# A change to a kernel

A Trainium2 kernel in raw Bass for eight cores. Each change is traced through the code before it is run; then its result is given, and at the end why.

## The inputs

From the reference program:

~~~python
kernel_name = 'mk_sandwich_d1_jaxref_2048_ee11a4'
def setup_inputs(seed: int = 0):
    np.random.seed(seed)
    _w = jnp.asarray
    def _L0_attn_setup():
        import jax, jax.numpy as jnp
        import numpy as np
        B, T, C = (4, 4096, 2048)
        def _scan_op(a, bb):
            g_i, v_i = a
            g_j, v_j = bb
            return (g_j * g_i, g_j * v_i + v_j)
        key = jax.random.key(seed)
        k1, k2 = jax.random.split(key)
        x = jax.random.normal(k1, (B, T, C), dtype=jnp.float32)
        W = jax.random.normal(k2, (2 * C, C), dtype=jnp.float32) * (1.0 / np.sqrt(C))
        b = jnp.zeros((2 * C,), dtype=jnp.float32)
        return {'x': x, 'W': W, 'b': b}
    _L0_attn_in = _L0_attn_setup()
    def _L0_ffn_setup():
        import jax, jax.numpy as jnp
        import numpy as np
        B, S, D, H = (8, 4096, 2048, 5120)
        def ternarize_weight(w):
            abs_mean = jnp.maximum(jnp.mean(jnp.abs(w)), 1e-05)
            thr = 0.7 * abs_mean
            one = jnp.ones((), dtype=w.dtype)
            q = jnp.where(w > thr, one, jnp.where(w < -thr, -one, jnp.zeros((), dtype=w.dtype)))
            return w + jax.lax.stop_gradient(q * abs_mean - w)
        key = jax.random.key(seed)
        k1, k2, k3 = jax.random.split(key, 3)
        x = jax.random.normal(k1, (B, S, D), dtype=jnp.float32)
        w_fc = jax.random.normal(k2, (H, D), dtype=jnp.float32) / np.sqrt(D).astype(np.float32)
        w_proj = jax.random.normal(k3, (D, H), dtype=jnp.float32) / np.sqrt(H).astype(np.float32)
        return {'x': x, 'w_fc': w_fc, 'w_proj': w_proj}
    _L0_ffn_in = _L0_ffn_setup()
    _d = {
        "L0_attn_x": _L0_attn_in["x"],
        "L0_attn_W": _L0_attn_in["W"],
        "L0_attn_b": _L0_attn_in["b"],
        "L0_ffn_w_fc": _L0_ffn_in["w_fc"],
        "L0_ffn_w_proj": _L0_ffn_in["w_proj"],
    }
    _x0 = _d["L0_attn_x"]
    _d["L0_attn_x"] = jax.random.normal(jax.random.fold_in(jax.random.key(seed), 1), (16, 2048, 2048), dtype=_x0.dtype)
    del _x0
    return _d
~~~

## The kernel

This version passes the check below. Parts that the changes do not touch are left out, as marked.

~~~python
import collections
import contextlib
import numpy as np
import concourse.bass as bass
import concourse.mybir as mybir
from concourse.bass_utils import run_bass_kernel_spmd
F32 = mybir.dt.float32
BF16 = mybir.dt.bfloat16
FP8 = mybir.dt.float8e4
AF = mybir.ActivationFunctionType
ALU = mybir.AluOpType
AX = mybir.AxisListType
T, C, D, H = 4096, 2048, 4096, 5120
SEQ = 2048
EPS = 1e-5
P = 128
KC = C // P
NP = C // P
CHA = 256
NA = T // CHA
TA = CHA // P
CHF = 512
NF = T // CHF
TF = CHF // P
HT = H // P
NCB = C // 512
HG = 2
NW = 5
NST = 4
NPC = 5
HH = HT // 2
NS = 14
NZ = 7
QDT = FP8
NX = 4
NHT = 21
AHEAD = 9
K2, T2 = KC // 2, CHF // 2
NPR = T // P // 2
NW_IN = NP * 4
BELOW = 1.0 - 2.0 ** -24
class Passed:
    def __init__(self, e):
        self.e, self.at = e, {}
    def wait_ge(self, sem, value):
        if self.at.get(sem.name, 0) < value:
            self.at[sem.name] = value
            self.e.wait_ge(sem, value)
class Work:
    def __init__(self):
        self.order, self.nth, self.count = [], {}, collections.Counter()
    def do(self, what, *at):
        self.count[what] += 1
        self.nth[(what, *at)] = self.count[what]
        self.order.append((what, *at))
    def mark(self, what, *at):
        self.count[what] += 1
        self.nth[(what, *at)] = self.count[what]
    def __call__(self, what, *at):
        return self.nth[(what, *at)]
    def has(self, what, *at):
        return (what, *at) in self.nth
PRODUCTS = (
# ... lines 64 to 69 left out
    (6, (((2, 2), "add", 1),)),
)
SEVEN = (
    (5, ((1, 2), (1, 1)), (), ()),
    (2, ((2, 1), (2, 2)), (), ()),
    (3, (), (((1, 2), "add"), ((2, 2), "rsub")), ((1, 2),)),
    (1, (), (((1, 1), "rsub"), ((2, 2), "add")), ()),
    (7, (), (((1, 1), "add"),), ()),
    (4, (), (((1, 1), "add"), ((2, 1), "add")), ((1, 1), (2, 1))),
    (6, (), (((2, 2), "sub"),), ((2, 2),)),
)
ROW_SUMS = {5: (11, 12, ALU.add), 7: (12, 22, ALU.subtract), 2: (21, 22, ALU.add), 6: (21, 11, ALU.subtract),
            1: (11, 22, ALU.add)}
def hidden_at(k, j):
    n = k * NP + j
    return NHT + n if n < NX else (n - NX) % NHT
def plan():
    w = Work()
    do, mark = w.do, w.mark
    ring, size = [0], [4]
    last = {}
    w.bank, w.bank_before = {}, {}
    def take_bank(*u):
        n = ring[0] % size[0]
        ring[0] += 1
        w.bank[u], w.bank_before[u] = n, last.get(n)
        last[n] = u
# ... lines 97 to 109 left out
    def w_load():
        for n in range(NW_IN):
            if n + NW - 1 < NW_IN and n:
                do("w_in", n + NW - 1)
            do("w_cast", n)
            if n % 2:
                yield
    phase, half = [""], [False]
    slabs = [0]
    def slab_ahead(n, of):
        while slabs[0] < of + min(n + 3, 2 * HT):
            do("slab_in", slabs[0])
            slabs[0] += 1
    def abs_pass(s):
        phase[0] = "abs"
        for n in range(2 * HT):
            slab_ahead(n, s * 320 // 2)
            do("abs", s, n)
            yield
    def mean_abs(s):
        do("mean_sum", s)
        yield
        yield
        yield
        take_bank("mean_mm", s)
        do("mean_mm", s)
        yield
        do("mean_thr", s)
# ... lines 138 to 140 left out
        phase[0] = "tern"
# ... lines 142 to 156 left out
        phase[0] = "tern"
# ... lines 158 to 173 left out
    def gemm1(k, j):
        take_bank("gemm1", k, j)
        do("gemm1", k, j)
    def trans(k, tt, pairs):
        for j in pairs:
            do("trans", k, tt, j)
    def back_do(k, parts):
        for p in parts.split():
            what = {"x": "res_in", "s": "stats2", "t": "join", "q": "stats3", "n": "norm3"}[p[0]]
            do(what, k, int(p[1]))
            if what == "join":
                for b in range(4, 8):
                    last[b] = ("join", k, int(p[1]))
    BACK = {3: "s0", 4: "t0", 5: "q0", 7: "s1 n0", 8: "x1", 11: "t1", 12: "q1", 14: "n1"}
    def back_slot(k, j):
        if j < 3:
            trans(k, 0, [12 + j])
        back_do(k, BACK.get(j, ""))
    def back_late(k, j):
        if j == 2:
            trans(k, 0, [15])
        if j == 5:
            trans(k, 1, range(NP))
# ... lines 197 to 199 left out
    def take_z(*u):
        i = nz[0] % NZ
        nz[0] += 1
        w.z[u], w.z_before[u] = i, z_last.get(i)
        z_last[i] = u
    def take_hst(*u):
        i = nhst[0] % NST
        nhst[0] += 1
        w.hst[u] = i
        mark("hst%d" % i, *u)
        return i
    def fc(q, ht):
        take_bank("fc", q, ht)
        take_z("fc", q, ht)
        if ht % HG == 0:
            take_hst("fc", q, ht)
        mark("fin", "fc", q, ht)
        do("fc", q, ht)
        if ht % HG:
            do("h_store", "fc", q, ht - 1)
    def seven(q, g):
        take_hst("seven", q, g, 1)
        take_hst("seven", q, g, 2)
        done = {1: 0, 2: 0}
        for m, puts, adds, ends in SEVEN:
            take_bank("seven", q, g, m)
            for rc in puts:
                take_z("seven", q, g, rc)
                mark("put", q, g, rc)
            for rc, _ in adds:
                mark("add", q, g, rc, m)
            for rc in ends:
                mark("fin", "seven", q, g, rc)
            do("seven", q, g, m)
            for r, _ in ends:
                done[r] += 1
                if done[r] == 2:
                    do("h_store", "seven", q, g, r)
            yield
    def chunk_stored(q):
        w.stored[q] = {i: w.count["hst%d" % i] for i in range(NST)}
    w.slot, w.slot_after, slot_free = {}, {}, []
    w.sums, nsum = {}, [0]
    w.y_before, y_last = {}, {}
    def a_in(p, r, c):
        i, after = slot_free.pop(0)
        w.slot[p, r, c], w.slot_after[p, r, c] = i, after
        mark("slot%d" % i, p, r, c)
        do("a_in", p, r, c)
    def a_sum(p, m):
        w.sums[p, m] = nsum[0]
        nsum[0] += 1
        do("a_sum", p, m)
    def prod(p, m):
        for c in range(2):
            take_bank("prod", p, m, c)
            mark("prod_mm", p, m, c)
            for (r, h), how, end in dict(PRODUCTS)[m]:
                u = ("y_set" if how == "set" else "y_add", p, r, h, c, m)
                mark(*u)
                w.y_before[u] = y_last.get((r, h, c))
                y_last[r, h, c] = u
                if end:
                    mark("y_stat", p, r, h, c)
        do("prod", p, m)
# ... lines 265 to 294 left out
    def step(g, n=1):
        for _ in range(n):
            if next(g, "end") == "end":
                return
    def drain(g):
        for _ in g:
            pass
# ... lines 302 to 306 left out
    WL = w_load()
# ... lines 308 to 316 left out
    ROWS = rows()
# ... lines 318 to 343 left out
    PREP = prep_fc()
    for k in range(2, NA):
        end = k == NA - 1
# ... lines 347 to 378 left out
    def prep_two(rate):
        owed[0] += rate
        while owed[0] >= 1.0:
            owed[0] -= 1.0
            step(PREP2)
        if half[0]:
            step(PREP2)
    for ht in range(HT):
        if ht < NP:
            back_slot(NA - 1, ht)
        if ht in (15, 21, 27, 33):
# ... lines 390 to 399 left out
    chunk_stored(0)
    size[0], ring[0] = 8, 0
    plain = list(range(NS, HH)) + list(range(HH + NS, HT))
    FIRST = 2
    for q in range(1, NF):
        end = q == NF - 1
        if end:
            drain(PREP2)
        do("t_make", q)
        if q == 1:
            for g in range(HT - 30, NS):
                do("wx_place", g)
        for ht in plain[:FIRST]:
            fc(q, ht)
        for g in range(0, NS, 2):
            for n, _ in enumerate(seven(q, g)):
                if not end and n < 6:
                    prep_two(0.34 if phase[0] == "abs" else 0.28)
        if end:
            slot_free += [(i, [("seven", q, NS - 2, 6)]) for i in range(3)]
            a_in(0, 1, 1)
            do("w7_in", 3)
            a_in(0, 2, 2)
            a_in(0, 1, 2)
            for m in (1, 5, 7):
                do("w7_in", m)
        for n, ht in enumerate(plain[FIRST:]):
            if not end:
                if n == 0:
                    for tt in range(TF):
                        do("x3_in", q + 1, tt)
                if n < 8:
                    prep_two(1.6 if phase[0] == "abs" else 0.97)
            elif n == 6:
                do("w7_in", 4)
            fc(q, ht)
        chunk_stored(q)
# ... lines 437 to 444 left out
def build_program():
    nc = bass.Bass("TRN2", target_bir_lowering=False)
    x_d = nc.dram_tensor("x", [T // P, P, C], F32, kind="ExternalInput").ap()
    w_d = nc.dram_tensor("W", [NP, 2, 2, P, 8 * P], F32, kind="ExternalInput").ap()
    bT_d = nc.dram_tensor("bT", [P, D // P], F32, kind="ExternalInput").ap()
    wfc_d = nc.dram_tensor("wfc", [HT, 2, P, 8 * P], F32, kind="ExternalInput").ap()
    wpj_d = nc.dram_tensor("wpj", [2, HH, 2, P, 2 * 512], F32, kind="ExternalInput").ap()
    id32_d = nc.dram_tensor("id32", [P, P], F32, kind="ExternalInput").ap()
    out_d = nc.dram_tensor("out", [T // P, P, C], F32, kind="ExternalOutput").ap()
    x1_d = nc.dram_tensor("x1_s", [T // P, P, C], F32).ap()
    qfc_d = nc.dram_tensor("qfc_s", [HT, P, KC * P], QDT).ap()
    xh_d = nc.dram_tensor("xh_s", [T // P, P, C], BF16).ap()
    w7_d = nc.dram_tensor("w7_s", [7, P, 2, HH, 512], QDT).ap()
    h_d = nc.dram_tensor("h_s", [T // P, P, HT * P], BF16).ap()
    est = contextlib.ExitStack()
    sem = lambda n: est.enter_context(nc.semaphore(n))
    sems = lambda n, k: [sem(f"{n}{i}") for i in range(k)]
    with est:
        def sb(stack, n, s, d):
            return stack.enter_context(nc.sbuf_tensor(n, s, d))
# ... lines 465 to 467 left out
        def columns(name, names, w):
            t = sb(est, name, [P, w * len(names)], F32)
            return {n: t[:, w * i:w * i + w] for i, n in enumerate(names)}
# ... lines 471 to 498 left out
        cf = contextlib.ExitStack()
        wx1 = sb(cf, "wx1", [P, 4, 3, 1024], QDT)
        sb(cf, "gap2", [P, 12 * 1024], FP8)
        hst_b = [sb(cf, f"hst_b{i}", [P, TF, HG, P], BF16) for i in range(NST)]
        wx2 = sb(cf, "wx2", [P, 1, 3, 1024], QDT)
        cf.close()
        sb(est, "below", [P, 39 * 1024], FP8)
        psA = [est.enter_context(nc.psum_tensor(f"psA{i}", [P, 512], F32)) for i in range(4)]
        psB = est.enter_context(nc.psum_tensor("psB", [P, 2048], F32))
        banks = [t[:, :] for t in psA] + [psB[:, i * 512:(i + 1) * 512] for i in range(4)]
# ... lines 509 to 518 left out
        rf = contextlib.ExitStack()
        xn1T0 = sb(rf, "xn1T0", [P, KC, CHF], BF16)
        zb = [sb(rf, f"zb{i}", [P, CHF], F32) for i in range(NZ)]
        wq = sb(rf, "wq", [P, HT, KC * P], QDT)
        xn1T1 = sb(rf, "xn1T1", [P, KC, CHF], BF16)
        q4 = [sb(rf, f"q4_{i}", [P, 4, 512], QDT) for i in range(2)]
        q5 = [sb(rf, f"q5_{i}", [P, 5, 512], QDT) for i in range(2)]
        tx = sb(rf, "tx", [P, KC // 2, CHF // 2], BF16)
        wx0 = sb(rf, "wx0", [P, 9, 3, 1024], QDT)
        rf.close()
        xn1T = [xn1T0, xn1T1]
        wx = [t[:, g] for t, n in ((wx0, 9), (wx1, 4), (wx2, 1)) for g in range(n)]
        rh = contextlib.ExitStack()
        sb(rh, "gap3", [P, 126 * 1024], FP8)
        hst_a = [sb(rh, f"hst_a{i}", [P, TF, HG, P], BF16) for i in range(NST)]
# ... lines 534 to 551 left out
        d_const, d_xin, d_xs, d_xh = sem("d_const"), sem("d_xin"), sem("d_xs"), sem("d_xh")
        d_w, d_slab, d_turn, d_turn1 = sems("d_w", NW), sems("d_slab", 3), sems("d_turn", 2), sem("d_turn_row1")
        d_xr, d_x1, d_q, d_wq = sems("d_xr", 2), sems("d_x1", 2), sems("d_q", 3), sems("d_wq", 10)
        d_x3, d_hs, d_q7, d_w7 = sems("d_x3", 2), sems("d_hs", NST), sems("d_q7", 2), sems("d_w7", 7)
        d_pc, d_xb, d_out = sems("d_pc", NPC), sems("d_xb", 2), sems("d_out", 2)
        s_gemm1, s_trans, s_mean_mm, s_fc, s_seven, s_prod = map(sem, (
            "s_gemm1", "s_trans", "s_mean_mm", "s_fc", "s_seven", "s_prod"))
# ... lines 559 to 565 left out
        s_fin, s_put, s_add, s_wx_make, s_wx_place, s_xsum = map(sem, (
            "s_fin", "s_put", "s_add", "s_wx_make", "s_wx_place", "s_xsum"))
        s_a_sum, s_y_set, s_y_add, s_y_stat, s_stats4, s_rs4, s_shift4, s_out = map(sem, (
            "s_a_sum", "s_y_set", "s_y_add", "s_y_stat", "s_stats4", "s_rs4", "s_shift4", "s_out"))
        w = plan()
        LAST_SEVEN = ("seven", NF - 1, NS - 2, 6)
        DONE_W = 2 * NP
        def cast_sem(n):
            return (s_wgate, s_wvalue)[n // 2 % 2], n // 4 * 2 + n % 2 + 1
        def xin_nth(n):
            return n if n else 1
        def turn_nth(n):
            return sum((m // 2 - n // 2) % 2 == 0 for m in range(n + 1) if m != 1)
        def xr_nth(k, tt):
            return TA * k + tt if k else 1
        def rows_buf(k, tt):
            return (xr2, 1) if (k, tt) == (0, 1) else (xr, 0)
        def slab_of(m):
            return (NW_IN + m) % 3
        def x3_landed(q):
            return 16 * TF * (q // 2 + 1)
        def operand(q, m):
            x, o = xn1T[q % 2], xn1T[(q + 1) % 2]
            quarter = lambda t, r, c: t[:, (r - 1) * K2:r * K2, (c - 1) * T2:c * T2]
            return {3: quarter(o, 1, 1), 1: quarter(o, 1, 2), 7: quarter(o, 2, 1), 4: quarter(o, 2, 2),
                    6: tx[:, :, :], 5: quarter(x, 2, 2), 2: quarter(x, 1, 1)}[m]
        X_SUMS = ((3, (1, 2), (2, 2), ALU.subtract), (1, (1, 1), (2, 2), ALU.add), (7, (2, 1), (2, 2), ALU.add),
                  (4, (2, 1), (1, 1), ALU.subtract), (6, (1, 1), (1, 2), ALU.add))
        XSUM_NTH = {m: n + 1 for n, (m, _, _, _) in enumerate(X_SUMS)}
        def wq_of(g, r, c):
            return wq[:, g + HH * (r - 1), (c - 1) * K2 * P:c * K2 * P]
        def fc_weight(g, m, ct):
            c = slice(ct * P, (ct + 1) * P)
            if m in (1, 5, 2):
                return wx[g][:, {1: 0, 5: 1, 2: 2}[m], c]
            return wq_of(g, *{3: (1, 1), 4: (2, 2), 7: (1, 2), 6: (2, 1)}[m])[:, c]
        def hidden(k, j, a, b):
            i = hidden_at(k, j)
            return hTr[:, i, a:b] if i < NHT else hTx[:, i - NHT, a:b]
        def hst_of(q, i):
            return (hst_b if q else hst_a)[i]
        def y_at(r, h, c):
            return y[r - 1][:, ((h - 1) * 2 + c) * 512:((h - 1) * 2 + c + 1) * 512]
        def rows_of(p, rc):
            return pc[w.slot[p, rc // 10, rc % 10]]
        def rows_landed(p, rc):
            i = w.slot[p, rc // 10, rc % 10]
            return d_pc[i], 16 * w("slot%d" % i, p, rc // 10, rc % 10)
        def pj_half(n):
            return q4[(n // 2) % 2][:, 2 * (n % 2):2 * (n % 2) + 2, :].rearrange("p a n -> p (a n)")
        with nc.Block() as block:
            @block.sync
            def _(e):
                p = Passed(e)
                for what, *at in w.order:
# ... lines 621 to 684 left out
                    elif what == "x3_in":
                        q, tt = at
                        n = q * TF + tt
                        p.wait_ge(d_xh, 16 * w("norm3", n // TA, n % TA))
                        if q < 2:
                            p.wait_ge(s_gemm1, w("gemm1", NA - 1, (1, NP - 1)[q]))
                        else:
                            p.wait_ge(s_seven, w("seven", q - 1, NS - 2, 6))
                        e.dma_start(out=xn1T[q % 2][:, :, tt * P:(tt + 1) * P], in_=xh_d[n],
                                    transpose=True).then_inc(d_x3[q % 2], 16)
                    elif what == "w7_in":
                        m, = at
                        p.wait_ge(s_seven, w(*LAST_SEVEN))
                        if m in (4, 2, 6):
                            p.wait_ge(s_fc, w("fc", NF - 1, HH - 1 if m == 4 else HT - 1))
                        if m == 6:
                            p.wait_ge(s_fin, 2 * w.count["fin"])
                        p.wait_ge(d_q7[0], 16 * HT)
                        p.wait_ge(d_q7[1], 16 * HT)
# ... lines 704 to 739 left out
            def _(e):
                p = Passed(e)
                def bank_empty(*u):
                    if w.bank_before[u] is None:
                        return
                    what, *at = w.bank_before[u]
                    if what == "gemm1":
                        p.wait_ge(s_gates, 2 * w("scan", *at))
                    elif what == "mean_mm":
                        p.wait_ge(s_mean_thr, 3 * at[0] + 1)
                    elif what == "join":
                        p.wait_ge(s_join, 2 * w("join", *at))
                    elif what == "fc":
                        p.wait_ge(s_fin, 2 * w("fin", "fc", *at) - 1)
                    elif what == "seven":
                        q, g, m = at
                        puts, adds = next((a, b) for n, a, b, _ in SEVEN if n == m)
                        if adds:
                            p.wait_ge(s_add, w("add", q, g, adds[-1][0], m))
                        else:
                            p.wait_ge(s_put, w("put", q, g, puts[-1]))
                    elif what == "prod":
                        a, m, c = at
                        (r, h), how, _ = dict(PRODUCTS)[m][-1]
                        if how == "set":
                            p.wait_ge(s_y_set, w("y_set", a, r, h, c, m))
                        else:
                            p.wait_ge(s_y_add, w("y_add", a, r, h, c, m))
                for what, *at in w.order:
# ... lines 769 to 796 left out
                    elif what == "fc":
# ... lines 798 to 800 left out
                        p.wait_ge(d_wq[ht // 4], 16)
                        p.wait_ge(d_x3[q % 2], x3_landed(q))
                        for ct in range(KC):
                            mm = e.matmul(bank, wq[:, ht, ct * P:(ct + 1) * P], xn1T[q % 2][:, ct, :],
                                          start=(ct == 0), stop=(ct == KC - 1))
                        mm.then_inc(s_fc, 1)
                    elif what == "seven":
                        q, g, m = at
                        bank = banks[w.bank["seven", q, g, m]]
                        bank_empty("seven", q, g, m)
                        if m in XSUM_NTH:
                            p.wait_ge(s_xsum, 5 * (q - 1) + XSUM_NTH[m])
                        p.wait_ge(s_wx_place, 2 * w("wx_place", g + 1))
                        for s in range(2):
                            for ct in range(K2):
                                mm = e.matmul(bank[:, s * T2:(s + 1) * T2], fc_weight(g + s, m, ct),
                                              operand(q, m)[:, ct, :], start=(ct == 0), stop=(ct == K2 - 1))
                        mm.then_inc(s_seven, 1)
                    elif what == "prod":
                        a, m = at
# ... lines 821 to 835 left out
            def _(e):
                p = Passed(e)
                def row_stats(s_done, first, src, st, mv, ve, scaled):
                    for j in range(4):
                        e.bn_stats(st[:, 6 * j:6 * j + 6], src[:, 512 * j:512 * j + 512]).then_inc(s_done, 1)
                    p.wait_ge(s_done, first + 4)
                    p.wait_ge(*scaled)
                    e.bn_aggr(mv, st[:, :]).then_inc(s_done, 1)
                    p.wait_ge(s_done, first + 5)
                    e.tensor_scalar(out=ve, in0=mv[:, 1:2], scalar1=EPS, scalar2=None, op0=ALU.add).then_inc(s_done, 1)
                    e.tensor_scalar(out=mv[:, 0:1], in0=mv[:, 0:1], scalar1=-1.0, scalar2=None,
                                    op0=ALU.mult).then_inc(s_done, 1)
                for what, *at in w.order:
# ... lines 849 to 939 left out
                    elif what == "pj_sum":
# ... lines 941 to 952 left out
                        e.tensor_tensor(out=q5[k][:, 4, :], in0=q4[k][:, 0, :], in1=q4[k][:, 3, :],
                                        op=ALU.add, saturate=False).then_inc(s_pj_sum, 1)
                    elif what == "wx_make":
                        g, = at
                        p.wait_ge(d_wq[g // 4], 16)
                        p.wait_ge(d_wq[(g + HH) // 4], 16)
                        p.wait_ge(s_trans, w.count["trans"])
                        p.wait_ge(s_gemm1, w.count["gemm1"])
                        p.wait_ge(s_scan, w.count["scan"])
                        p.wait_ge(s_norm1, w.count["norm1"])
                        for i in range(3):
                            p.wait_ge(d_q[i], 16 * ((80 - i + 2) // 3))
                        for n, (a, b) in enumerate((((1, 1), (2, 2)), ((1, 1), (1, 2)), ((2, 1), (2, 2)))):
                            e.tensor_tensor(out=wx[g][:, n, :], in0=wq_of(g, *a), in1=wq_of(g, *b), op=ALU.add,
                                            saturate=False).then_inc(s_wx_make, 1)
                    elif what == "wx_place":
                        g, = at
                        p.wait_ge(s_wx_make, 3 * w("wx_make", g))
                        p.wait_ge(s_fc, w("fc", 0, g + HH))
                        e.tensor_tensor(out=wq_of(g, 1, 2), in0=wq_of(g, 1, 2), in1=wq_of(g, 2, 2), op=ALU.subtract,
                                        saturate=False).then_inc(s_wx_place, 1)
                        e.tensor_tensor(out=wq_of(g, 2, 1), in0=wq_of(g, 1, 1), in1=wq_of(g, 2, 1), op=ALU.subtract,
                                        saturate=False).then_inc(s_wx_place, 1)
                    elif what == "t_make":
                        q, = at
                        p.wait_ge(s_fc, w("fc", q - 1, HT - 1))
                        if q > 1:
                            p.wait_ge(s_seven, w("seven", q - 1, NS - 2, 6))
                        p.wait_ge(d_x3[q % 2], x3_landed(q))
                        quarter = lambda r, c: xn1T[q % 2][:, (r - 1) * K2:r * K2, (c - 1) * T2:c * T2]
                        for m, a, b, o in X_SUMS:
                            e.tensor_tensor(out=operand(q, m), in0=quarter(*a), in1=quarter(*b), op=o).then_inc(s_xsum, 1)
                    elif what == "seven":
                        q, g, m = at
                        bank = banks[w.bank["seven", q, g, m]]
                        for rc, how in next(a for n, _, a, _ in SEVEN if n == m):
                            z = zb[w.z["seven", q, g, rc]][:, :]
                            p.wait_ge(s_seven, w("seven", q, g, m))
                            p.wait_ge(s_put, w("put", q, g, rc))
                            earlier = [n for n, _, a, _ in SEVEN if rc in dict(a)]
                            if earlier[0] != m:
                                p.wait_ge(s_add, w("add", q, g, rc, earlier[earlier.index(m) - 1]))
                            a, b, o = {"add": (z, bank, ALU.add), "sub": (z, bank, ALU.subtract),
                                       "rsub": (bank, z, ALU.subtract)}[how]
                            e.tensor_tensor(out=z, in0=a, in1=b, op=o).then_inc(s_add, 1)
                    elif what == "a_sum":
                        a, m = at
                        one, two, o = ROW_SUMS[m]
# ... lines 1001 to 1003 left out
                        if n == 0:
                            p.wait_ge(s_fin, 2 * w.count["fin"])
                        elif n == 1:
                            for i in range(NST):
# ... lines 1008 to 1071 left out
            def _(e):
                p = Passed(e)
                def square(nth, z, q, user, out, src):
                    i = w.hst[user]
                    p.wait_ge(s_fin, 2 * nth - 1)
                    if w("hst%d" % i, *user) > 1:
                        p.wait_ge(d_hs[i], 16 * (w("hst%d" % i, *user) - 1))
                    if q:
                        p.wait_ge(d_x1[0], 16 * xr_nth(NA - 1, TA - 1))
                        p.wait_ge(s_norm3, w.count["norm3"])
                    e.activation(out=out, in_=src, func=AF.Square).then_inc(s_fin, 1)
                def z_empty(*u):
                    if w.z_before[u] is not None:
                        what, *at = w.z_before[u]
                        p.wait_ge(s_fin, 2 * w("fin", what, *at))
                for what, *at in w.order:
# ... lines 1088 to 1162 left out
                    elif what == "fc":
# ... lines 1164 to 1166 left out
                        user = ("fc", q, ht - ht % HG)
                        p.wait_ge(s_fc, w("fc", q, ht))
                        z_empty("fc", q, ht)
                        e.activation(out=z[:, :], in_=banks[w.bank["fc", q, ht]], func=AF.Relu,
                                     scale=amc["am_fc"][:, :]).then_inc(s_fin, 1)
                        square(nth, z, q, user, hst_of(q, w.hst[user])[:, :, ht % HG, :],
                               z[:, :].rearrange("p (a b) -> p a b", a=TF))
                    elif what == "seven":
                        q, g, m = at
                        puts, ends = next((a, b) for n, a, _, b in SEVEN if n == m)
                        for rc in puts:
                            p.wait_ge(s_seven, w("seven", q, g, m))
                            z_empty("seven", q, g, rc)
                            e.copy(out=zb[w.z["seven", q, g, rc]][:, :],
                                   in_=banks[w.bank["seven", q, g, m]]).then_inc(s_put, 1)
                        for r, c in ends:
                            z = zb[w.z["seven", q, g, (r, c)]]
                            nth = w("fin", "seven", q, g, (r, c))
                            user = ("seven", q, g, r)
                            p.wait_ge(s_add, w("add", q, g, (r, c), m))
                            e.activation(out=z[:, :], in_=z[:, :], func=AF.Relu,
                                         scale=amc["am_fc"][:, :]).then_inc(s_fin, 1)
                            square(nth, z, q, user, hst_of(q, w.hst[user])[:, 2 * c - 2:2 * c, :, :].rearrange(
                                "p a s b -> p s a b"), z[:, :].rearrange("p (s a b) -> p s a b", s=2, a=2))
# ... lines 1191 to 1211 left out
            def _(e):
                p = Passed(e)
                for what, *at in w.order:
# ... lines 1215 to 1257 left out
                    elif what == "norm3":
                        k, tt = at
                        p.wait_ge(s_norm3, w("norm3", k, tt))
                        e.dma_start(out=xh_d[k * TA + tt], in_=xn3[:, :]).then_inc(d_xh, 16)
                    elif what == "h_store":
                        user = tuple(at)
                        q, i = user[1], w.hst[user]
                        if user[0] == "fc":
                            ht = user[2]
                            p.wait_ge(s_fin, 2 * w("fin", "fc", q, ht + 1))
                        else:
                            g, r = user[2:]
                            ht = g + HH * (r - 1)
                            p.wait_ge(s_fin, 2 * w("fin", "seven", q, g, (r, 1 if r == 1 else 2)))
                        e.dma_start(out=h_d[q * TF:(q + 1) * TF, :, ht * P:(ht + HG) * P].rearrange("a p c -> p a c"),
                                    in_=hst_of(q, i)[:, :, :, :].rearrange("p a s b -> p a (s b)")
                                    ).then_inc(d_hs[i], 16)
# ... lines 1275 to 1303 left out
        in_maps.append(dict(x=xs, W=Wl, bT=bT, wfc=wfcl, wpj=wpjl, id32=id32))
# ... lines 1305 to 1308 left out
~~~

## The check

Each version is built for the chip and then run in the instruction-level simulator with its race detector on. The run must end, and the outputs must be finite and agree with the reference within bounds. A version can fail by a data race, a semaphore race, a deadlock, NaN or inf, wrong values, a read of memory that it has not written, or a refusal by the build. The simulator fills memory that was never written with NaN and refuses most reads of bytes that still belong to an earlier tile.

## Change 1, to the kernel above

~~~diff
--- before.py
+++ after.py
@@ -29,7 +29,7 @@
 NST = 4
 NPC = 5
 HH = HT // 2
-NS = 14
+NS = 16
 NZ = 7
 QDT = FP8
 NX = 4
@@ -70,14 +70,15 @@
     (6, (((2, 2), "add", 1),)),
 )
 SEVEN = (
-    (5, ((1, 2), (1, 1)), (), ()),
-    (2, ((2, 1), (2, 2)), (), ()),
-    (3, (), (((1, 2), "add"), ((2, 2), "rsub")), ((1, 2),)),
-    (1, (), (((1, 1), "rsub"), ((2, 2), "add")), ()),
-    (7, (), (((1, 1), "add"),), ()),
-    (4, (), (((1, 1), "add"), ((2, 1), "add")), ((1, 1), (2, 1))),
-    (6, (), (((2, 2), "sub"),), ((2, 2),)),
+    (1, "A", (1, 1), None, None),
+    (2, "C", None, (1, 1), (1, 1)),
+    (6, "A", (1, 2), None, None),
+    (5, "B", (2, 2), None, None),
+    (7, "A", None, (2, 2), (2, 2)),
+    (3, "B", None, (1, 2), (1, 2)),
+    (4, "A", None, None, (2, 1)),
 )
+LAST_OF = {"C": 2, "B": 3, "A": 4}
 ROW_SUMS = {5: (11, 12, ALU.add), 7: (12, 22, ALU.subtract), 2: (21, 22, ALU.add), 6: (21, 11, ALU.subtract),
             1: (11, 22, ALU.add)}
 def hidden_at(k, j):
@@ -217,25 +218,26 @@
         do("fc", q, ht)
         if ht % HG:
             do("h_store", "fc", q, ht - 1)
-    def seven(q, g):
-        take_hst("seven", q, g, 1)
-        take_hst("seven", q, g, 2)
-        done = {1: 0, 2: 0}
-        for m, puts, adds, ends in SEVEN:
-            take_bank("seven", q, g, m)
-            for rc in puts:
-                take_z("seven", q, g, rc)
-                mark("put", q, g, rc)
-            for rc, _ in adds:
-                mark("add", q, g, rc, m)
-            for rc in ends:
-                mark("fin", "seven", q, g, rc)
-            do("seven", q, g, m)
-            for r, _ in ends:
-                done[r] += 1
-                if done[r] == 2:
-                    do("h_store", "seven", q, g, r)
-            yield
+    def seven(q, *groups):
+        for m, chain, put, add, end in SEVEN:
+            for g in groups:
+                if m in (1, 2, 5):
+                    take_bank("seven", q, g, chain)
+                if put:
+                    take_z("seven", q, g, put)
+                    mark("put", q, g, put)
+                if add:
+                    mark("add", q, g, add)
+                if m in (2, 7):
+                    take_hst("seven", q, g, end[0])
+                if end:
+                    if not add:
+                        take_z("seven", q, g, end)
+                    mark("fin", "seven", q, g, end)
+                do("seven", q, g, m)
+                if m in (3, 4):
+                    do("h_store", "seven", q, g, end[0])
+                yield m
     def chunk_stored(q):
         w.stored[q] = {i: w.count["hst%d" % i] for i in range(NST)}
     w.slot, w.slot_after, slot_free = {}, {}, []
@@ -400,7 +402,6 @@
     chunk_stored(0)
     size[0], ring[0] = 8, 0
     plain = list(range(NS, HH)) + list(range(HH + NS, HT))
-    FIRST = 2
     for q in range(1, NF):
         end = q == NF - 1
         if end:
@@ -409,28 +410,26 @@
         if q == 1:
             for g in range(HT - 30, NS):
                 do("wx_place", g)
-        for ht in plain[:FIRST]:
-            fc(q, ht)
-        for g in range(0, NS, 2):
-            for n, _ in enumerate(seven(q, g)):
-                if not end and n < 6:
-                    prep_two(0.34 if phase[0] == "abs" else 0.28)
+        for g in range(0, NS, 4):
+            for m in seven(q, g, g + 2):
+                if not end and m != 4:
+                    prep_two(0.3 if phase[0] == "abs" else 0.25)
         if end:
-            slot_free += [(i, [("seven", q, NS - 2, 6)]) for i in range(3)]
+            slot_free += [(i, [("seven", q, NS - 2, 4)]) for i in range(3)]
             a_in(0, 1, 1)
             do("w7_in", 3)
             a_in(0, 2, 2)
             a_in(0, 1, 2)
             for m in (1, 5, 7):
                 do("w7_in", m)
-        for n, ht in enumerate(plain[FIRST:]):
+        for n, ht in enumerate(plain):
             if not end:
                 if n == 0:
                     for tt in range(TF):
                         do("x3_in", q + 1, tt)
                 if n < 8:
                     prep_two(1.6 if phase[0] == "abs" else 0.97)
-            elif n == 6:
+            elif n == 4:
                 do("w7_in", 4)
             fc(q, ht)
         chunk_stored(q)
@@ -500,7 +499,7 @@
         wx1 = sb(cf, "wx1", [P, 4, 3, 1024], QDT)
         sb(cf, "gap2", [P, 12 * 1024], FP8)
         hst_b = [sb(cf, f"hst_b{i}", [P, TF, HG, P], BF16) for i in range(NST)]
-        wx2 = sb(cf, "wx2", [P, 1, 3, 1024], QDT)
+        wx2 = sb(cf, "wx2", [P, 2, 3, 1024], QDT)
         cf.close()
         sb(est, "below", [P, 39 * 1024], FP8)
         psA = [est.enter_context(nc.psum_tensor(f"psA{i}", [P, 512], F32)) for i in range(4)]
@@ -523,11 +522,10 @@
         xn1T1 = sb(rf, "xn1T1", [P, KC, CHF], BF16)
         q4 = [sb(rf, f"q4_{i}", [P, 4, 512], QDT) for i in range(2)]
         q5 = [sb(rf, f"q5_{i}", [P, 5, 512], QDT) for i in range(2)]
-        tx = sb(rf, "tx", [P, KC // 2, CHF // 2], BF16)
-        wx0 = sb(rf, "wx0", [P, 9, 3, 1024], QDT)
+        wx0 = sb(rf, "wx0", [P, 10, 3, 1024], QDT)
         rf.close()
         xn1T = [xn1T0, xn1T1]
-        wx = [t[:, g] for t, n in ((wx0, 9), (wx1, 4), (wx2, 1)) for g in range(n)]
+        wx = [t[:, g] for t, n in ((wx0, 10), (wx1, 4), (wx2, 2)) for g in range(n)]
         rh = contextlib.ExitStack()
         sb(rh, "gap3", [P, 126 * 1024], FP8)
         hst_a = [sb(rh, f"hst_a{i}", [P, TF, HG, P], BF16) for i in range(NST)]
@@ -568,7 +566,7 @@
         s_a_sum, s_y_set, s_y_add, s_y_stat, s_stats4, s_rs4, s_shift4, s_out = map(sem, (
             "s_a_sum", "s_y_set", "s_y_add", "s_y_stat", "s_stats4", "s_rs4", "s_shift4", "s_out"))
         w = plan()
-        LAST_SEVEN = ("seven", NF - 1, NS - 2, 6)
+        LAST_SEVEN = ("seven", NF - 1, NS - 2, 4)
         DONE_W = 2 * NP
         def cast_sem(n):
             return (s_wgate, s_wvalue)[n // 2 % 2], n // 4 * 2 + n % 2 + 1
@@ -587,18 +585,16 @@
         def operand(q, m):
             x, o = xn1T[q % 2], xn1T[(q + 1) % 2]
             quarter = lambda t, r, c: t[:, (r - 1) * K2:r * K2, (c - 1) * T2:c * T2]
-            return {3: quarter(o, 1, 1), 1: quarter(o, 1, 2), 7: quarter(o, 2, 1), 4: quarter(o, 2, 2),
-                    6: tx[:, :, :], 5: quarter(x, 2, 2), 2: quarter(x, 1, 1)}[m]
-        X_SUMS = ((3, (1, 2), (2, 2), ALU.subtract), (1, (1, 1), (2, 2), ALU.add), (7, (2, 1), (2, 2), ALU.add),
-                  (4, (2, 1), (1, 1), ALU.subtract), (6, (1, 1), (1, 2), ALU.add))
-        XSUM_NTH = {m: n + 1 for n, (m, _, _, _) in enumerate(X_SUMS)}
+            return {1: quarter(x, 1, 1), 2: quarter(x, 2, 1), 3: quarter(x, 2, 2), 5: quarter(o, 1, 1),
+                    6: quarter(o, 1, 2), 7: quarter(o, 2, 1), 4: quarter(o, 2, 2)}[m]
+        XSUM_NTH = {5: 1, 6: 2, 7: 3, 4: 4}
         def wq_of(g, r, c):
             return wq[:, g + HH * (r - 1), (c - 1) * K2 * P:c * K2 * P]
         def fc_weight(g, m, ct):
             c = slice(ct * P, (ct + 1) * P)
-            if m in (1, 5, 2):
-                return wx[g][:, {1: 0, 5: 1, 2: 2}[m], c]
-            return wq_of(g, *{3: (1, 1), 4: (2, 2), 7: (1, 2), 6: (2, 1)}[m])[:, c]
+            if m in (5, 6, 3):
+                return wx[g][:, {5: 0, 6: 1, 3: 2}[m], c]
+            return wq_of(g, *{1: (1, 1), 2: (1, 2), 4: (2, 2), 7: (2, 1)}[m])[:, c]
         def hidden(k, j, a, b):
             i = hidden_at(k, j)
             return hTr[:, i, a:b] if i < NHT else hTx[:, i - NHT, a:b]
@@ -689,7 +685,7 @@
                         if q < 2:
                             p.wait_ge(s_gemm1, w("gemm1", NA - 1, (1, NP - 1)[q]))
                         else:
-                            p.wait_ge(s_seven, w("seven", q - 1, NS - 2, 6))
+                            p.wait_ge(s_seven, w("seven", q - 1, NS - 2, 4))
                         e.dma_start(out=xn1T[q % 2][:, :, tt * P:(tt + 1) * P], in_=xh_d[n],
                                     transpose=True).then_inc(d_x3[q % 2], 16)
                     elif what == "w7_in":
@@ -752,12 +748,11 @@
                     elif what == "fc":
                         p.wait_ge(s_fin, 2 * w("fin", "fc", *at) - 1)
                     elif what == "seven":
-                        q, g, m = at
-                        puts, adds = next((a, b) for n, a, b, _ in SEVEN if n == m)
-                        if adds:
-                            p.wait_ge(s_add, w("add", q, g, adds[-1][0], m))
+                        q, g, chain = at
+                        if chain == "A":
+                            p.wait_ge(s_fin, 2 * w("fin", "seven", q, g, (2, 1)) - 1)
                         else:
-                            p.wait_ge(s_put, w("put", q, g, puts[-1]))
+                            p.wait_ge(s_add, w("add", q, g, {"B": (1, 2), "C": (1, 1)}[chain]))
                     elif what == "prod":
                         a, m, c = at
                         (r, h), how, _ = dict(PRODUCTS)[m][-1]
@@ -806,15 +801,30 @@
                         mm.then_inc(s_fc, 1)
                     elif what == "seven":
                         q, g, m = at
-                        bank = banks[w.bank["seven", q, g, m]]
-                        bank_empty("seven", q, g, m)
+                        chain = next(c for n, c, *_ in SEVEN if n == m)
+                        bank = banks[w.bank["seven", q, g, chain]]
+                        if m in (1, 2, 5):
+                            bank_empty("seven", q, g, chain)
+                        elif m == 6:
+                            p.wait_ge(s_put, w("put", q, g, (1, 1)))
+                        elif m == 7:
+                            p.wait_ge(s_put, w("put", q, g, (1, 2)))
+                        elif m == 3:
+                            p.wait_ge(s_put, w("put", q, g, (2, 2)))
+                        else:
+                            p.wait_ge(s_add, w("add", q, g, (2, 2)))
+                        p.wait_ge(d_x3[q % 2], x3_landed(q))
                         if m in XSUM_NTH:
-                            p.wait_ge(s_xsum, 5 * (q - 1) + XSUM_NTH[m])
-                        p.wait_ge(s_wx_place, 2 * w("wx_place", g + 1))
+                            p.wait_ge(s_xsum, 4 * (q - 1) + XSUM_NTH[m])
+                        if m in (5, 6, 3):
+                            p.wait_ge(s_wx_make, 3 * w("wx_make", g + 1))
+                        elif m == 7:
+                            p.wait_ge(s_wx_place, w("wx_place", g + 1))
                         for s in range(2):
                             for ct in range(K2):
                                 mm = e.matmul(bank[:, s * T2:(s + 1) * T2], fc_weight(g + s, m, ct),
-                                              operand(q, m)[:, ct, :], start=(ct == 0), stop=(ct == K2 - 1))
+                                              operand(q, m)[:, ct, :], start=(m in (1, 2, 5) and s == 0 and ct == 0),
+                                              stop=(ct == K2 - 1), skip_group_check=True)
                         mm.then_inc(s_seven, 1)
                     elif what == "prod":
                         a, m = at
@@ -962,39 +972,51 @@
                         p.wait_ge(s_norm1, w.count["norm1"])
                         for i in range(3):
                             p.wait_ge(d_q[i], 16 * ((80 - i + 2) // 3))
-                        for n, (a, b) in enumerate((((1, 1), (2, 2)), ((1, 1), (1, 2)), ((2, 1), (2, 2)))):
-                            e.tensor_tensor(out=wx[g][:, n, :], in0=wq_of(g, *a), in1=wq_of(g, *b), op=ALU.add,
-                                            saturate=False).then_inc(s_wx_make, 1)
+                        if g == NS - 1:
+                            p.wait_ge(d_xh, 16 * w.count["norm3"])
+                        first = 3 * (w("wx_make", g) - 1)
+                        s1_, s2_, s4_ = (wx[g][:, n, :] for n in range(3))
+                        e.tensor_tensor(out=s1_, in0=wq_of(g, 2, 1), in1=wq_of(g, 2, 2), op=ALU.add,
+                                        saturate=False).then_inc(s_wx_make, 1)
+                        p.wait_ge(s_wx_make, first + 1)
+                        e.tensor_tensor(out=s2_, in0=s1_, in1=wq_of(g, 1, 1), op=ALU.subtract,
+                                        saturate=False).then_inc(s_wx_make, 1)
+                        p.wait_ge(s_wx_make, first + 2)
+                        e.tensor_tensor(out=s4_, in0=wq_of(g, 1, 2), in1=s2_, op=ALU.subtract,
+                                        saturate=False).then_inc(s_wx_make, 1)
                     elif what == "wx_place":
                         g, = at
                         p.wait_ge(s_wx_make, 3 * w("wx_make", g))
                         p.wait_ge(s_fc, w("fc", 0, g + HH))
-                        e.tensor_tensor(out=wq_of(g, 1, 2), in0=wq_of(g, 1, 2), in1=wq_of(g, 2, 2), op=ALU.subtract,
-                                        saturate=False).then_inc(s_wx_place, 1)
                         e.tensor_tensor(out=wq_of(g, 2, 1), in0=wq_of(g, 1, 1), in1=wq_of(g, 2, 1), op=ALU.subtract,
                                         saturate=False).then_inc(s_wx_place, 1)
                     elif what == "t_make":
                         q, = at
                         p.wait_ge(s_fc, w("fc", q - 1, HT - 1))
                         if q > 1:
-                            p.wait_ge(s_seven, w("seven", q - 1, NS - 2, 6))
+                            p.wait_ge(s_seven, w("seven", q - 1, NS - 2, 4))
                         p.wait_ge(d_x3[q % 2], x3_landed(q))
+                        first = 4 * (q - 1)
                         quarter = lambda r, c: xn1T[q % 2][:, (r - 1) * K2:r * K2, (c - 1) * T2:c * T2]
-                        for m, a, b, o in X_SUMS:
-                            e.tensor_tensor(out=operand(q, m), in0=quarter(*a), in1=quarter(*b), op=o).then_inc(s_xsum, 1)
+                        e.tensor_tensor(out=operand(q, 5), in0=quarter(1, 2), in1=quarter(1, 1),
+                                        op=ALU.subtract).then_inc(s_xsum, 1)
+                        p.wait_ge(s_xsum, first + 1)
+                        e.tensor_tensor(out=operand(q, 6), in0=quarter(2, 2), in1=operand(q, 5),
+                                        op=ALU.subtract).then_inc(s_xsum, 1)
+                        e.tensor_tensor(out=operand(q, 7), in0=quarter(2, 2), in1=quarter(1, 2),
+                                        op=ALU.subtract).then_inc(s_xsum, 1)
+                        p.wait_ge(s_xsum, first + 2)
+                        e.tensor_tensor(out=operand(q, 4), in0=quarter(2, 1), in1=operand(q, 6),
+                                        op=ALU.subtract).then_inc(s_xsum, 1)
                     elif what == "seven":
                         q, g, m = at
-                        bank = banks[w.bank["seven", q, g, m]]
-                        for rc, how in next(a for n, _, a, _ in SEVEN if n == m):
-                            z = zb[w.z["seven", q, g, rc]][:, :]
+                        chain, _, add, _ = next(v for n, *v in SEVEN if n == m)
+                        if add:
+                            z = zb[w.z["seven", q, g, add]][:, :]
                             p.wait_ge(s_seven, w("seven", q, g, m))
-                            p.wait_ge(s_put, w("put", q, g, rc))
-                            earlier = [n for n, _, a, _ in SEVEN if rc in dict(a)]
-                            if earlier[0] != m:
-                                p.wait_ge(s_add, w("add", q, g, rc, earlier[earlier.index(m) - 1]))
-                            a, b, o = {"add": (z, bank, ALU.add), "sub": (z, bank, ALU.subtract),
-                                       "rsub": (bank, z, ALU.subtract)}[how]
-                            e.tensor_tensor(out=z, in0=a, in1=b, op=o).then_inc(s_add, 1)
+                            p.wait_ge(s_put, w("put", q, g, add))
+                            e.tensor_tensor(out=z, in0=z, in1=banks[w.bank["seven", q, g, chain]],
+                                            op=ALU.add).then_inc(s_add, 1)
                     elif what == "a_sum":
                         a, m = at
                         one, two, o = ROW_SUMS[m]
@@ -1173,18 +1195,23 @@
                                z[:, :].rearrange("p (a b) -> p a b", a=TF))
                     elif what == "seven":
                         q, g, m = at
-                        puts, ends = next((a, b) for n, a, _, b in SEVEN if n == m)
-                        for rc in puts:
+                        chain, put, add, end = next(v for n, *v in SEVEN if n == m)
+                        bank = banks[w.bank["seven", q, g, chain]]
+                        if put:
                             p.wait_ge(s_seven, w("seven", q, g, m))
-                            z_empty("seven", q, g, rc)
-                            e.copy(out=zb[w.z["seven", q, g, rc]][:, :],
-                                   in_=banks[w.bank["seven", q, g, m]]).then_inc(s_put, 1)
-                        for r, c in ends:
-                            z = zb[w.z["seven", q, g, (r, c)]]
-                            nth = w("fin", "seven", q, g, (r, c))
+                            z_empty("seven", q, g, put)
+                            e.copy(out=zb[w.z["seven", q, g, put]][:, :], in_=bank).then_inc(s_put, 1)
+                        if end:
+                            r, c = end
+                            z = zb[w.z["seven", q, g, end]]
+                            nth = w("fin", "seven", q, g, end)
                             user = ("seven", q, g, r)
-                            p.wait_ge(s_add, w("add", q, g, (r, c), m))
-                            e.activation(out=z[:, :], in_=z[:, :], func=AF.Relu,
+                            if add:
+                                p.wait_ge(s_add, w("add", q, g, end))
+                            else:
+                                p.wait_ge(s_seven, w("seven", q, g, m))
+                                z_empty("seven", q, g, end)
+                            e.activation(out=z[:, :], in_=z[:, :] if add else bank, func=AF.Relu,
                                          scale=amc["am_fc"][:, :]).then_inc(s_fin, 1)
                             square(nth, z, q, user, hst_of(q, w.hst[user])[:, 2 * c - 2:2 * c, :, :].rearrange(
                                 "p a s b -> p s a b"), z[:, :].rearrange("p (s a b) -> p s a b", s=2, a=2))
@@ -1268,7 +1295,7 @@
                         else:
                             g, r = user[2:]
                             ht = g + HH * (r - 1)
-                            p.wait_ge(s_fin, 2 * w("fin", "seven", q, g, (r, 1 if r == 1 else 2)))
+                            p.wait_ge(s_fin, 2 * w("fin", "seven", q, g, (r, 2 if r == 1 else 1)))
                         e.dma_start(out=h_d[q * TF:(q + 1) * TF, :, ht * P:(ht + HG) * P].rearrange("a p c -> p a c"),
                                     in_=hst_of(q, i)[:, :, :, :].rearrange("p a s b -> p a (s b)")
                                     ).then_inc(d_hs[i], 16)
~~~

### Trace

1. The diff, hunk by hunk.
- `NS` 14→16, so 16 row pairs use seven products and `plain` shrinks.
- `SEVEN` becomes (m, chain, put, add, end). Chains A, B and C are PSUM accumulators. `LAST_OF` is new.
- `seven()` interleaves two groups. It takes three banks, four z and two hst per group.
- The chunk loop loses `FIRST`; pairs run as g, g+2; `prep_two` rates change; `w7_in(4)` moves to n==4.
- Layout: `wx2` 1→2, `wx0` 9→10, `tx` removed.
- Last-seven keys change from m=6 to m=4.
- `operand`, `XSUM_NTH` and `fc_weight` are rewritten.
- PE: `bank_empty`, waits, `start` flags, `skip_group_check`.
- DVE: `wx_make` chained, `wx_place` one write, `t_make` four sums, three of them chained, at most one add per product.
- ScalarE: one put or one end per product; (2,1) is read straight from the bank.
- `h_store` waits on a different final quarter.

2. Algebra. With A as weights and B as `quarter`, `wx_make` gives S1=A21+A22, S2=S1−A11, S4=A12−S2, and `wx_place` turns (2,1) into S3=A11−A21. `t_make` gives T1=B12−B11 in operand 5, T2=B22−T1 in 6, B22−B12 in 7 and B21−T2 in 4. `fc_weight` pairs 5 with S1, 6 with S2, 3 with S4, 7 with S3, 1 with A11, 2 with A12 and 4 with A22.
- z11 = P1, then +P2: C11.
- Chain A after 6 is U2=P1+P6, put into z12. After 7 it is U3. z22 = P5+U3: C22.
- Chain B after 3 is P5+P3, so z12 = U2+P5+P3: C12.
- Chain A after 4 is U3+A22(B21−T2): C21, with the sign right because T4 is negated.
The identity holds. If the weights are ternary units, S2 stays within 3 and S4 within 4, both exact in fp8. The T sums are bf16, two of them twice rounded. An error e1 in T1 leaves A11·e1 in C22, the order of an ordinary bf16 rounding.

3. Does `start` reset the right bits? `start=(m in (1, 2, 5) and s == 0 and ct == 0)` fires once per chain. The Trainium skill (PSUM) says a first_mm matmul clears the bits of the whole 2 KiB bank, and a later one overwrites where the bit is clear. So s=1, ct=0 overwrites columns 256..511, and ct≥1 adds. The bank is 512 fp32, one bank exactly. Products 6, 7, 4 and 3 never start, so they add. Each chain holds its own bank, so no other group's start clears it.

4. Readers of an accumulating bank. A: put(1,1) reads P1, and m=6 waits `s_put` for (1,1). put(1,2) reads U2, and m=7 waits for it. DVE add(2,2) reads U3, and m=4 waits `s_add` for (2,2). B: put(2,2) precedes m=3 by its wait. C has a single reader. The readers themselves wait `s_seven` of the product. Every PE write against a reader of the same bank is ordered.

5. Bank release. For a pair the takes are A(g), A(g+2), C, C, B, B. With ring 0 in q=1 that is banks 0..5. The next pair takes A=6,7, then C=0,1, B=2,3. C on bank 0 waits `2 * w("fin", "seven", q, g, (2, 1)) - 1`, the Relu that reads A. B on bank 2 waits add(1,1). Even with a `mean_mm` take between, a bank recurs eight takes later, after its pair has finished m=4 in plan order. Could PE wait on something behind it? m=4 of the old pair precedes m=2 of the new one, so no.

6. z slots, NZ=7. A pair from z0: (1,1) z0,z1; (1,2) z2,z3; (2,2) z4,z5; (2,1) z6,z0. The reuse of z0 waits the fin of (1,1) of the first group, issued at m=2. The next pair starts at z1, whose fin is also at m=2 of the older pair. `z_empty` is called in both put and direct-end paths. Earlier fins on ScalarE always come first, so no cycle.

7. Semaphore counts. `put`, `add` and `fin` are marked inside the same loop that emits `do("seven", q, g, m)`, and each engine walks the same order. At most one add per product, with a unique key, gives one increment each. ScalarE does a put or an end, never both, for one m. fin gives two increments, matching `2 * nth - 1`.

8. hst, NST=4. A pair takes four: r=1 of g and g+2 at m=2, r=2 at m=7. Stores are emitted at m=3 and m=4. r=1 writes (1,1) then (1,2), and the store waits (1,2); r=2 writes (2,2) then (2,1), and the store waits (2,1). Both are the later halves. `square` waits 16*(n−1) on `d_hs[i]`; the earlier user's store is already emitted. No slot is taken twice within a pair.

9. `t_make` overwrites `o` after `w("fc", q - 1, HT - 1)` and the last seven of q−1, product 4 of group 14. Groups run (0,2),(4,6),(8,10),(12,14), so that key exists and is last. Sum 6 waits first+1, sum 4 waits first+2, which covers the DVE read-after-write. PE waits 4*(q−1)+NTH; the multiplier matches four increments. `x3_in(q+1)` waits the final seven, so overwriting `o` is safe. Unsummed operands 1, 2, 3 are guarded by the added `d_x3` wait.

10. Weights. `wx_make` keeps three increments: first=3*(nth−1), waits first+1 and first+2. `wx_place` has one increment and m=7 waits `w("wx_place", g + 1)`. It overwrites (2,1) after all of `wx_make(g)` and after fc(0,g+20). The old wait of every product on placement is gone: 1, 2 and 4 read untouched wq, while 5, 6 and 3 wait `s_wx_make`. The printed tail places g=10..15; emission of makes and early places is left out.

11. Space. cf: 12+12+8+6 = 38 KiB, under the 39 KiB `below`. rf: tx 4 KiB + wx0 27 KiB become wx0 30 KiB, 1 KiB less. By sizes, wx0 now begins at 16+14+80+16+4+5 = 135 KiB, above hst_a at 126..134 KiB. Is the old tx range free when `wx_make` writes it in chunk 0, earlier than `t_make` did? `wx_make` waits all trans, gemm1, scan, norm1 and d_q; the prior tenants are in left-out lines. wx2[1], at 35..38 KiB of the cf region, is new. norm3 ends at j=14 of the last block, so the wait can be met if the make is emitted after it.

12. Tail. plain = 16..19, 36..39; fc 19 is n=3, so `w7_in(4)` at n==4 follows it in plan order, and its wait names that fc. `a_in` slots wait product 4 of group 14. The three w7 loads gated only by `LAST_SEVEN` see fewer live plain rows than before. `prep_two` totals: 48*0.3=14.4 against 42*0.34=14.3, and `drain(PREP2)` catches any rest.

13. Weighing. No printed line yields a race, cycle or wrong sum. Remaining doubts are the unseen tenants of the moved wx0 and wx2 bytes and the extra bf16 rounding. The riskiest new access is product 7 writing chain A's bank while ScalarE copies U2 from it; `p.wait_ge(s_put, w("put", q, g, (1, 2)))` closes it. The forecast is a pass.

Verdict before the run: it passes the check (chance of passing: 84 in 100).

### Result

The version passed the check. It also gave the right result on a Trainium2 chip.

## Why change 1 passed

A near version failed with a data race:

~~~text
RaceCondition: Single-core race (core 0)
READ(xn1T0) without proper synchronization with prior op WRITE(xn1T0) that updates d_x30 to 80, but this READ only waited on d_x30 >= 64. The prior op is SDMA packets on HWDGE queue of SP (qSPDynamicHW) engines 0,1,2,3,4,5,6,7,8,9,10,11,12,13,14,15 (#440 on engine 0).
Prior Instruction I-853 :  SP DmaTransposeAnt out=[dt.bfloat16@xn1T0_set:[[8192, 128], [512, 16], [1, 128]]] in=[dt.bfloat16@xh_s_set+2097152:[[2048, 128], [1, 2048]]] tile_src_rows=16 tile_src_cols=128  update:S[d_x30]+=16
[cut]
~~~

From that version to this one:

~~~diff
--- before.py
+++ after.py
@@ -814,4 +814,5 @@
                         else:
                             p.wait_ge(s_add, w("add", q, g, (2, 2)))
+                        p.wait_ge(d_x3[q % 2], x3_landed(q))
                         if m in XSUM_NTH:
                             p.wait_ge(s_xsum, 4 * (q - 1) + XSUM_NTH[m])
~~~

The place most easily broken is the read of the raw chunk in `xn1T[q % 2]` by TensorE. In this version the product order begins with m=1, whose operand is `1: quarter(x, 1, 1)`, with no sum by VectorE in front of it. `XSUM_NTH = {5: 1, 6: 2, 7: 3, 4: 4}` omits 1, 2 and 3, so `s_xsum` gives them no direct wait. The diff also removes `for ht in plain[:FIRST]`, whose `fc(q, ht)` came before the products and carried `p.wait_ge(d_x3[q % 2], x3_landed(q))` on the same engine.

The added line `p.wait_ge(d_x3[q % 2], x3_landed(q))` in the `seven` branch replaces that wait. For q=2 it asks for 16*4*(2//2+1) = 128.

The near version lacks exactly this line. Its message names a READ of `xn1T0` that had waited only on `d_x30 >= 64`, the landing of q=0, against a transpose that raises `d_x30` to 80, the first of the four loads of the next even chunk. The reader is not named, but the one line that differs stands in TensorE's `seven` branch, so the reader is a product of that branch; m=1 is the first of them to read the raw chunk of q=2. The rule comes from the message and the Trainium skill's DMA page: data has landed only at the full semaphore count, which the reader here had not waited for, itself or through an increment of another engine that had waited for it.

The trace in hindsight. The forecast was right. Step 9 decided it: unsummed operands 1, 2 and 3 "are guarded by the added `d_x3` wait". Step 13 ranks product 7 against the U2 copy as riskiest, while the near version's run broke at the chunk's landing. Two details of the trace are false, and neither touches the verdict. Step 2 says that two of the T sums are twice rounded, but only operand 6 is: operand 4 is made from operand 6, which is made from operand 5, so it carries three roundings. Step 12 counts three w7 loads gated only by `LAST_SEVEN`, but the printed branch adds an `s_fc` wait only for `m in (4, 2, 6)`, so there are four, m=3, 1, 5 and 7, and they also wait for `d_q7`. The pass settles, in the simulator only, the doubts over the left-out lines: the earlier tenants of the moved `wx0` and `wx2` bytes in step 11 and the unseen emission of the makes in step 10. The chip run gave the right result, so the extra bf16 rounding of step 2 is harmless there.

To carry over. When a reordering removes the first user of a DMA-filled buffer on an engine, check whether that user held the only wait for the landing, and that each new first reader is ordered after the landing of its own chunk, as by a wait for the full count, itself or through an increment of another engine that had waited for it.
